# Decoder block: self-attention, cross-attention, dense MLP and expert-choice mixture of experts

A Trainium2 kernel in raw Bass, and a series of changes to it. Each change is traced through the code, then its result is given.

The kernel is written per engine, and each engine block replays one list of entries from `schedule()` through `play`, which calls a handler only where that engine has one for the entry. Attention runs in sixteen groups of four heads, eight self and eight cross; row maxima, scores, exponentials and weighted values pass between the tensor, vector, scalar and pool engines through PSUM banks and the two `prob` buffers. An MLP, a layer norm and a gate follow per batch, and then eight experts per batch gather 128 tokens each, apply two matrix products with a Gelu between them, and scatter the weighted result back. The expert stage reuses `prob[0]` for `hidden` and `prob[1]` for `xin`, and alternates most buffers on `k % 2`. Only counted semaphores order the engines: each consumer waits for the producer's count, and each producer waits for the count that shows its buffer or bank has been read.

## The inputs

The reference program's inputs, by name, type and shape:

~~~text
x: float32 [2, 512, 128]
ctx_768: float32 [2, 77, 96]
L0_attn_W_qkv: float32 [384, 128]
L0_attn_W_o: float32 [128, 128]
L0_xattn_Wq: float32 [128, 128]
L0_xattn_bq: float32 [128]
L0_xattn_Wk: float32 [96, 128]
L0_xattn_bk: float32 [128]
L0_xattn_Wv: float32 [96, 128]
L0_xattn_bv: float32 [128]
L0_xattn_W1: float32 [128, 256]
L0_xattn_b1: float32 [256]
L0_xattn_W2: float32 [256, 128]
L0_xattn_b2: float32 [128]
L0_ffn_gate_w: float32 [128, 8]
L0_ffn_w1: float32 [8, 128, 512]
L0_ffn_w2: float32 [8, 512, 128]
~~~

## The kernel

This version passes the check below. Parts that the changes do not touch are left out, as marked.

~~~python
from contextlib import ExitStack
import numpy as np
import concourse.bass as bass
from concourse import mybir
F32 = mybir.dt.float32
BF16 = mybir.dt.bfloat16
F32R = mybir.dt.float32r
ALU = mybir.AluOpType
ACT = mybir.ActivationFunctionType
AX = mybir.AxisListType
P = 128
B, S, C, H = 2, 512, 128, 16
HD = C // H
NT = S // P
M, CT = 77, 96
MP = 80
E, CAP, FF = 8, 2 * S // 8, 512
NC = FF // P
G = 4
NG = H // G
SCALE = float(np.float32(HD ** -0.5))
EPS = 1e-5
PARTS = 3
SLOT_ROWS = PARTS * PARTS * HD
ALIBI = SLOT_ROWS
MAXROW = 96
ROWS = MAXROW + 2
VW = 32
def max_units(kind):
    if kind == "cross":
        return [(t, tuple(range(G)), M) for t in range(NT)]
    return ([(3, (h,), 4 * P) for h in range(G)] + [(2, (h,), 3 * P) for h in range(G)]
            + [(1, (0, 1), 2 * P), (1, (2, 3), 2 * P), (0, (0, 1, 2, 3), P)])
# ... lines 34 to 43 left out
WEIGHT = {"score_slot": 0.85, "cross_slot": 0.85, "max": 0.6, "negmax": 1.0, "values": 0.9, "values_out": 0.6,
# ... lines 45 to 48 left out
VALUE_SLOTS = (2, 3, 5, 6, 7, 8, 9)
NEGROW_DELAY = 3
LEAD_UNITS = 6
def together(streams, requires, bank_users):
    clocks, places, order, done = [0.0] * len(streams), [0] * len(streams), [], {}
    holder = None
    while True:
        choice = None
        for i, stream in enumerate(streams):
            if places[i] == len(stream):
                continue
            entry = stream[places[i]][1]
            needs = requires.get(entry, [])
            if any(need not in done for need in needs):
                continue
            if holder and holder[0] != i and entry and entry[0] in bank_users["all"]:
                continue
            at = max([clocks[i]] + [done[need] for need in needs])
            if choice is None or at < choice[0]:
                choice = (at, i)
        if choice is None:
            break
        at, i = choice
        weight, entry = streams[i][places[i]]
        places[i] += 1
        clocks[i] = at + weight
        if entry:
            order.append(entry)
            done[entry] = clocks[i]
            if holder and holder[0] == i and entry[0] == holder[1]:
                holder = None
            if entry[0] in bank_users["held"]:
                holder = (i, bank_users["held"][entry[0]])
    assert all(p == len(stream) for p, stream in zip(places, streams))
    return order
def schedule():
    def weigh(*entries):
        return [(WEIGHT[entry[0]], entry) for entry in entries]
    def maxima(n):
        return weigh(*[("max", n, i) for i in range(len(max_units(KIND(n))))])
    def finish(n):
        return weigh(*[("values", n, j) for j in range(NT if KIND(n) == "self" else 1)], ("values_out", n)) \
            + [(WEIGHT["pause"], None)] + weigh(("output", n))
    def step(n, ahead=(), lead=0):
        entries = []
        add = entries.append
        slot = WEIGHT["score_slot" if KIND(n) == "self" else "cross_slot"]
        exp = [("scores", n, i) for i in range(len(exp_units(KIND(n))))]
        mx = [("max", m, i) for m in ahead for i in range(len(max_units(KIND(m))))][lead:]
        n_slots = max(len(exp), len(mx))
        chunks = [entry for _, entry in finish(n - 1)] if n not in FIRST else []
        for i in range(n_slots):
            if i < len(exp):
                add((slot, exp[i]))
            for _ in range(-(-len(mx) // (n_slots - i))):
                add((0 if i < len(exp) else slot, mx.pop(0)))
                m, last = entries[-1][1][1:]
                if last == len(max_units(KIND(m))) - 1:
                    add((0, ("negmax", m)))
                    pending.append([m, NEGROW_DELAY if KIND(n) == "self" else 1])
            if pending:
                pending[0][1] -= 1
                if pending[0][1] < 0:
                    add((0, ("negrow", pending.pop(0)[0])))
            if chunks and (i in VALUE_SLOTS if n_slots > 6 else i >= 1):
                add((0, chunks.pop(0)))
        entries.extend((slot / 2, c) for c in chunks)
        return entries
    def tail(b):
        return weigh(("onT", b), ("residual", b), ("sum", b), ("norm", b), ("xnT", 1, b), ("q2", b), ("q2parts", b),
                     ("q2read", b))
    def mlp(b):
        return weigh(("onT", B + b), ("hidden", b, 0), ("hidden", b, 1), ("mlp", b), ("sum", B + b),
                     ("norm", B + b), ("xnT", 2, b), ("gate", b), ("probs", b), ("choice", b))
    def selection(b):
        return weigh(*[("top", b, r) for r in range(ROUNDS)], ("slots", b), ("slotsT", b))
    def experts(b):
        first, last = b * E, (b + 1) * E
        entries = [("choose", first), ("gather", first), ("turn", first), ("choose", first + 1)]
        for k in range(first, last):
            entries.append(("experts_hidden", k))
            if k + 1 < last:
                entries.append(("gather", k + 1))
            if k + 2 < last:
                entries.append(("choose", k + 2))
            entries.append(("experts_out", k))
            if k > first:
                entries.append(("combine", k - 1))
            if k + 1 < last:
                entries.append(("turn", k + 1))
        entries += [("combine", last - 1), ("combined", b)]
        return [(WEIGHT["expert"], entry) for entry in entries]
    def beginning(n):
        return maxima(n) + weigh(("negmax", n)) + [(0, ("negrow", n))]
    pending = []
    attention = maxima(0) + weigh(("negmax", 0)) + maxima(1)[0:LEAD_UNITS]
    attention.insert(3 - LEAD_UNITS, (0, ("negrow", 0)))
    attention += step(0, [1, 2], LEAD_UNITS) + weigh(("context_keys",))
    for n in range(1, 2 * NG - 2):
        attention += step(n, [n + 2])
    attention += step(6) + step(7, [8, 9]) + step(8, [10]) + step(9, [11]) + step(10) + step(11) + finish(11)
    attention += beginning(12) + beginning(13) + step(12, [14]) + step(13, [15]) + step(14) + step(15) + finish(15)
    chains = [tail(b) + mlp(b) + selection(b) + weigh(("finish", b)) for b in range(B)]
    requires = {("onT", 0): [("output", 3)], ("onT", 1): [("output", 7)], ("max", 8, 0): [("q2read", 0)],
                ("max", 12, 0): [("q2read", 1)], ("onT", 2): [("output", 11), ("q2parts", 1)],
                ("onT", 3): [("output", 15), ("choice", 0)], ("weights", 0): [("output", 7)],
                ("choose", 0): [("slotsT", 0)], ("choose", E): [("slotsT", 1)],
                ("finish", 0): [("combined", 0)], ("finish", 1): [("combined", 1)],
                ("experts_hidden", 0): [("weights", 3)]}
    bank_users = {"held": {"residual": "sum", "mlp": "sum", "q2": "q2parts"},
                  "all": ("onT", "residual", "xnT", "q2", "hidden", "mlp", "gate", "choice", "slotsT", "finish")}
    return together([attention + experts(0) + experts(1)] + chains + [weigh(*[("weights", i) for i in range(4)])],
                    requires, bank_users)
GROUPS = [("self", b, g) for b in range(B) for g in range(NG)] + [("cross", b, g) for b in range(B) for g in range(NG)]
NGR = len(GROUPS)
ROUNDS = CAP // 8
FIRST = (0, 12)
def KIND(n):
    return GROUPS[n][0]
MX_FIRST, ST_FIRST = [0], [0]
for _kind, _, _ in GROUPS:
    MX_FIRST.append(MX_FIRST[-1] + len(max_units(_kind)))
    ST_FIRST.append(ST_FIRST[-1] + len(exp_units(_kind)))
def play(handlers):
    for what, *args in schedule():
        if what in handlers:
            handlers[what](*args)
def split(engine, link, parts, value, rest):
    link(engine.tensor_copy(parts[:, 0], value))
    link(engine.tensor_tensor(rest, value, parts[:, 0], ALU.subtract))
    link(engine.tensor_copy(parts[:, 1], rest))
    return engine.tensor_tensor(parts[:, 2], rest, parts[:, 1], ALU.subtract)
def decoder_block(nc, x, first, ctxw, late, rows, k_fixed, q_fixed, k2_fixed, mw1, mw2, out):
    MXB, STB = 3, 2
    ctx = ExitStack()
    with ctx:
        def sb(name, shape, dt=F32):
            return ctx.enter_context(nc.sbuf_tensor(name, shape, dt))
        def sem(name):
            return ctx.enter_context(nc.semaphore(name))
        def cut(tile, *widths):
            at, res = 0, []
            for w in widths:
                res.append(tile[:, at:at + w])
                at += w
            return res
        ps = [ctx.enter_context(nc.psum_tensor(f"bank{i}", [P, 512], F32)) for i in range(8)]
        mx_banks = [ps[2], ps[3], ps[7]]
# ... lines 197 to 232 left out
        on = [sb(f"on{b}", [P, NT, C]) for b in range(B)]
        onT = [sb(f"onT{b}", [P, S]) for b in range(B)]
        mw1_sb = Ks[0][:].rearrange("p h s -> p (h s)").bitcast(F32).rearrange("p (e f) -> p e f", e=E)
        mw2_sb = Ks[1][:].rearrange("p h s -> p (h s)").bitcast(F32).rearrange("p (e c n) -> p e c n", e=E, c=NC)
# ... lines 237 to 240 left out
        top8 = sb("top8", [E, 8])
        gmax = sb("gmax", [P, NT])
        gsum = sb("gsum", [P, NT])
        pr = [sb(f"pr{b}", [P, NT, E]) for b in range(B)]
        pr_rest = sb("pr_rest", [P, NT, E])
        prs = [sb(f"prs{b}", [P, PARTS, NT, E], BF16) for b in range(B)]
        xns = [sb(f"xns{b}", [P, PARTS, NT, C], BF16) for b in range(B)]
        onehot = [sb(f"onehot{i}", [P, NT, CAP], BF16) for i in range(2)]
        scatter = [sb(f"scatter{i}", [P, S], F32R) for i in range(2)]
        ys = [sb(f"ys{i}", [P, 2, C], F32R) for i in range(2)]
        slT = [sb(f"slT{b}", [P, NT, E]) for b in range(B)]
        pslot = [sb(f"pslot{i}", [P, 1]) for i in range(2)]
        combT = [oT[b] for b in range(B)]
        hidden = [prob[0][:, i * S:(i + 1) * S] for i in range(2)]
        xin = [prob[1][:, i * CAP:(i + 1) * CAP] for i in range(2)]
        q_scr = [nc.dram_tensor(f"q_scr{i}", (PARTS, HD * H, S), BF16, kind="Internal").ap() for i in range(2 * B)]
        k_scr = [nc.dram_tensor(f"k_scr{b}", (PARTS, HD * H, S), BF16, kind="Internal").ap() for b in range(B)]
        k2_scr = nc.dram_tensor("k2_scr", (PARTS, HD * H, B * MP), BF16, kind="Internal").ap()
        s_x = [sem(f"s_x{b}") for b in range(B)]
        s_first = sem("s_first")
        s_ctxw = sem("s_ctxw")
        s_late = sem("s_late")
        s_moew = sem("s_moew")
        s_const = sem("s_const")
        s_fixed = [sem(f"s_fixed{b}") for b in range(B)]
        s_fixed2 = sem("s_fixed2")
        s_vpad = sem("s_vpad")
        s_dve = sem("s_dve")
        s_pool = sem("s_pool")
        s_identb = sem("s_identb")
        s_var = sem("s_var")
# ... lines 272 to 341 left out
        def _(sp):
            ROWS_OF_PART = PARTS * HD
            HALF = H // 2
            def write_q(i):
                sp.wait_ge(s_qparts, i + 1)
                sp.dma_start(q_scr[i].rearrange("p c s -> c p s"), qparts[i % 2][:]).then_inc(s_qscr, 16)
# ... lines 348 to 357 left out
            def write_k(i, scr, width):
                sp.wait_ge(s_kparts[i], 1)
                sp.dma_start(scr.rearrange("p c s -> c p s"), kparts[i % 2][:, :, 0:width]).then_inc(s_kscr, 16)
            def read_k(i, tile, scr):
                sp.wait_ge(s_kscr, 16 * (i + 1))
                src = scr.rearrange("p (d h) s -> (p d) h s", d=HD)
                for half in range(2):
                    heads = slice(HALF * half, HALF * (half + 1))
                    for r in range(PARTS):
                        sp.dma_start(tile[ROWS_OF_PART * r:ROWS_OF_PART * (r + 1), heads], src[:, heads])\
                            .then_inc(s_kstack[i][half], 16)
# ... lines 369 to 386 left out
            read_k(1, Ks[1], k_scr[1])
            def negmax(n):
                kind, b, g = GROUPS[n]
                sp.wait_ge(s_nmT, n + 1)
                sp.dma_start(Qs[b][MAXROW:ROWS, G * g:G * g + G], nmT[n % 2][:]).then_inc(s_nmrow[n % 2], 16)
            def context_keys():
                sp.dma_start(K2s[SLOT_ROWS:ROWS], k2_fixed).then_inc(s_fixed2, 16)
                write_k(2, k2_scr, B * MP)
                read_k(2, K2s, k2_scr)
            def weights(i):
                if i == 0:
                    sp.wait_ge(s_st, ST_FIRST[B * NG])
                tile, src = ((mw1_sb, mw1), (mw2_sb, mw2))[i // 2]
                half = slice(i % 2 * (E // 2), (i % 2 + 1) * (E // 2))
                sp.dma_start(tile[:, half], src[:, half]).then_inc(s_moew, 16)
            def finish(b):
                sp.wait_ge(s_fin, b + 1)
                sp.dma_start(out.rearrange("b (t p) c -> p b t c", p=P)[:, b], x_sb[:, b]).then_inc(s_out, 16)
# ... lines 405 to 409 left out
        def _(pool):
            links = 0
            def link(ins):
                nonlocal links
                links += 1
                ins.then_inc(s_pool, 1)
                pool.wait_ge(s_pool, links)
            def rstd_of(n, b):
                pool.wait_ge(s_var, n + 1)
                pool.tensor_tensor(rstd[:, NT * b:NT * b + NT], veps[:, NT * b:NT * b + NT], neghalf[:],
                                   ALU.pow).then_inc(s_rstd, 1)
            link(pool.memset(neghalf[:], -0.5))
            pool.memset(V2s[:], 0.0).then_inc(s_vpad, 1)
            pool.memset(Vs[0][:], 0.0).then_inc(s_vpad, 1)
            rstd_of(0, 0)
            link(pool.memset(maskb[:], 0.0))
            pool.affine_select(out=maskb[:], in_=maskb[:], compare_op=ALU.is_ge, fill=-1e30, base=0,
                               pattern=[[-1, P]], channel_multiplier=1).then_inc(s_const, 1)
            pool.wait_ge(s_vpad, 2)
            pool.memset(V2s[:, :, :, HD:HD + 1], 1.0).then_inc(s_vpad, 1)
            pool.memset(Vs[0][:, :, :, HD:HD + 1], 1.0).then_inc(s_vpad, 1)
            rstd_of(1, 1)
            pool.memset(Vs[1][:], 0.0).then_inc(s_vpad, 1)
            pool.wait_ge(s_vpad, 5)
            pool.memset(Vs[1][:, :, :, HD:HD + 1], 1.0).then_inc(s_vpad, 1)
            for i, width in ((1, S), (2, B * MP)):
                pool.wait_ge(s_kfull, i + 1)
                if i == 2:
                    pool.wait_ge(s_kscr, 16)
                split(pool, link, kparts[i % 2][:, :, 0:width], full[2][:, 0:width], rest[2][:, 0:width])\
                    .then_inc(s_kparts[i], 1)
                pool.wait_ge(s_kparts[i], 1)
            link(pool.memset(ones[:], 1.0))
            def scores(n, i):
                if KIND(n) == "cross":
                    return
                at, width, blocks = exp_units("self")[i]
                pool.wait_ge(s_exp, ST_FIRST[n] + i + 1)
                nb = len(blocks)
                if nb == 1:
                    v = prob[n % 2][:, at:at + P].unsqueeze(1)
                else:
                    step = blocks[1][2]
                    v = prob[n % 2][:, at:at + S].rearrange("p (n s) -> p n s", s=P)[:, 0:step // P + 1:step // P, :]
                pool.affine_select(out=v, in_=v, compare_op=ALU.is_ge, fill=0.0, base=0,
                                   pattern=[[0, nb], [1, P]], channel_multiplier=-1).then_inc(s_causal, 1)
            def reciprocal_deviation(i):
                b = i % B
                rstd_of(B + i, b)
                if i < B:
                    if i == 0:
                        pool.wait_ge(s_late, 32)
                    pool.wait_ge(s_centred, i + 1)
                    pool.tensor_tensor(x_sb[:, b], x_sb[:, b], b2_sb.unsqueeze(1).to_broadcast([P, NT, C]), ALU.add)\
                        .then_inc(s_b2, 1)
            def split_tokens(ln, b):
                if ln == 2:
                    pool.wait_ge(s_norm, B + b + 1)
                    split(pool, link, xns[b], xn[:, b], rest[2][:].rearrange("p (t c) -> p t c", t=NT))\
                        .then_inc(s_xns, 1)
            def split_probs(b):
                pool.wait_ge(s_pr, b + 1)
                split(pool, link, prs[b], pr[b][:], pr_rest[:]).then_inc(s_prs, 1)
            play({"scores": scores, "xnT": split_tokens, "choice": split_probs,
                  "norm": reciprocal_deviation})
        @block.scalar
        def _(act):
            def copy_xnT(i, b, bank):
                act.wait_ge(s_xnTp, i + 1)
                act.copy(xnT[:, b], bank[:]).then_inc(s_xnT, 1)
            def copy_values(b):
                act.wait_ge(s_vp, b + 1)
                act.wait_ge(s_vpad, 4 + 2 * b)
                act.copy(Vs[b][:, :, :, 0:HD], v_banks[b][:].rearrange("p (t h d) -> p t h d", t=NT, d=HD))\
                    .then_inc(s_v, 1)
            def scale_queries(b):
                act.wait_ge(s_qp, b + 1)
                act.activation(full[3 * b][:], q_banks[b][:], ACT.Copy, scale=SCALE).then_inc(s_qfull, 1)
            def copy_keys(i, width):
                act.wait_ge(s_kp, i + 1)
                if i == 2:
                    act.wait_ge(s_kparts[1], 1)
                if i < B:
                    act.copy(full[1 + i][:, 0:width], k_banks[i][:, 0:width]).then_inc(s_kfull, 1)
                else:
                    act.activation(full[2][:, 0:width], k_banks[i][:, 0:width], ACT.Identity, bias=bk_sb[:, 0:1])\
# ... lines 496 to 507 left out
            def negmax_out(n):
                act.wait_ge(s_nmTp, n + 1)
                if n >= 2:
                    act.wait_ge(s_nmrow[n % 2], 16 * (n // 2))
                act.copy(nmT[n % 2][:], tp_bank[:].bitcast(BF16)[0:2 * G, 0:S]).then_inc(s_nmT, 1)
            def scores(n, i):
                rows = P if KIND(n) == "self" else M
                at, width, blocks = exp_units(KIND(n))[i]
                seq = ST_FIRST[n] + i
                act.wait_ge(s_st, seq + 1)
                if n >= 2:
                    act.wait_ge(s_pv, n - 1)
                act.activation(prob[n % 2][0:rows, at:at + width], st_banks[seq % STB][0:rows, 0:width],
                               ACT.Exp).then_inc(s_exp, 1)
            def values_out(n):
                act.wait_ge(s_pv, n + 1)
                if n >= 2:
                    act.wait_ge(s_oTp, n - 1)
                act.copy(oT[n % 2][:], pv_bank[:]).then_inc(s_oT, 1)
            def scale_tokens(i):
                b = i % B
                act.wait_ge(s_centred, i + 1)
                act.wait_ge(s_rstd, B + i + 1)
                for t in range(NT):
                    ins = act.activation(xn[:, b, t], xn[:, b, t], ACT.Copy, scale=rstd[:, NT * b + t:NT * b + t + 1])
                ins.then_inc(s_norm, 1)
            def hidden_mlp(b, j):
                act.wait_ge(s_h1p, 2 * b + j + 1)
                act.activation(h1[b][:, j], tail_bank[:], ACT.Relu, bias=b1_sb[:, j:j + 1]).then_inc(s_h1, 1)
            def gate(b):
                act.wait_ge(s_gz, b + 1)
                act.activation(pr[b][:], pr[b][:], ACT.Exp).then_inc(s_gexp, 1)
            def turn(k):
                act.wait_ge(s_turn, k + 1)
                if k >= 2:
                    act.wait_ge(s_comb, k - 1)
                act.copy(scatter[k % 2][:], turn_bank[:].bitcast(BF16)[:, 0:S]).then_inc(s_scatter, 1)
            def experts_hidden(k):
                act.wait_ge(s_hid, k + 1)
                if k >= 2:
                    act.wait_ge(s_yp, k - 1)
                act.activation(hidden[k % 2], hid_banks[k % 2][:], ACT.Gelu).then_inc(s_gelu, 1)
            def experts_out(k):
                act.wait_ge(s_yp, k + 1)
                act.wait_ge(s_pslot, k + 1)
                if k >= 2:
                    act.wait_ge(s_comb, k - 1)
                act.activation(ys[k % 2][:, 0], y_bank[:, 0:C], ACT.Copy, scale=pslot[k % 2][:, 0:1])\
                    .then_inc(s_yhi, 1)
            def gathered(b):
                act.wait_ge(s_comb, E * (b + 1))
                act.copy(combT[b][:], comb_bank[:]).then_inc(s_combT, 1)
            play({"negrow": negmax_out, "norm": scale_tokens, "combined": gathered, "scores": scores, "values_out": values_out,
                  "xnT": lambda ln, b: copy_xnT(B * ln + b, b, tail_bank), "hidden": hidden_mlp, "gate": gate,
                  "turn": turn, "experts_hidden": experts_hidden, "experts_out": experts_out})
        @block.vector
        def _(dve):
            links = 0
            def link(ins):
                nonlocal links
                links += 1
                ins.then_inc(s_dve, 1)
                dve.wait_ge(s_dve, links)
            def statistics(b):
                for t in range(NT):
                    ins = dve.bn_stats(stats[:, t], x_sb[:, b, t])
                link(ins)
                for t in range(NT):
                    ins = dve.bn_aggr(mv[:, NT * b + t], stats[:, t])
                link(ins)
                dve.tensor_scalar(veps[:, NT * b:NT * b + NT], mv[:, NT * b:NT * b + NT, 1], EPS, None, ALU.add)\
                    .then_inc(s_var, 1)
            def normalise_tokens(n, b):
                dve.wait_ge(s_rstd, n + 1)
                for t in range(NT):
                    i = NT * b + t
                    ins = dve.tensor_scalar(xn[:, b, t], x_sb[:, b, t], mv[:, i, 0:1], rstd[:, i:i + 1],
                                            ALU.subtract, ALU.mult)
                ins.then_inc(s_xn, 1)
                dve.wait_ge(s_xn, n + 1)
            def split_queries(i, value):
                if i >= B:
                    dve.wait_ge(s_qscr, 16 * (i - 1))
                split(dve, link, qparts[i % 2], value, rest[0][:]).then_inc(s_qparts, 1)
            def cross_queries(b):
                dve.wait_ge(s_qp, B + b + 1)
                dve.tensor_scalar(full[0][:], tail_bank[:], bq_sb[:, 0:1], SCALE, ALU.add, ALU.mult)\
                    .then_inc(s_q2full, 1)
                dve.wait_ge(s_q2full, b + 1)
                split_queries(B + b, full[0][:])
# ... lines 598 to 615 left out
            def maxima(n, i):
                t, heads, keys = max_units(KIND(n))[i]
                seq = MX_FIRST[n] + i
                dve.wait_ge(s_mx, seq + 1)
                bank = mx_banks[seq % MXB][:, 0:len(heads) * keys].rearrange("p (h k) -> p h k", k=keys)
                dve.tensor_reduce(nmax[n % 2][:, t, heads[0]:heads[0] + len(heads)], bank, AX.X, ALU.max,
                                  negate=True).then_inc(s_mxfree, 1)
            def negmax(n):
                dve.wait_ge(s_mxfree, MX_FIRST[n + 1])
                if n >= 2:
                    dve.wait_ge(s_nmTp, n - 1)
                link(dve.tensor_copy(nmp[n % 2][:, :, 0, :], nmax[n % 2][:]))
                dve.tensor_tensor(nmp[n % 2][:, :, 1, :], nmax[n % 2][:], nmp[n % 2][:, :, 0, :], ALU.subtract)\
                    .then_inc(s_nmp, 1)
            def output(n):
                kind, b, g = GROUPS[n]
                dve.wait_ge(s_oTp, n + 1)
# ... lines 633 to 636 left out
                dve.tensor_tensor(o, tp[:, :, :, 0:HD], rden[:].unsqueeze(3).to_broadcast([P, NT, G, HD]),
                                  ALU.mult).then_inc(s_on, 1)
                dve.wait_ge(s_on, n + 1)
            def copy_onT(i):
                dve.wait_ge(s_onTp, i + 1)
                dve.tensor_copy(onT[i % B][:], tail_bank[:]).then_inc(s_onT, 1)
            def add_residual(i, b):
                dve.wait_ge(s_resp, i + 1)
                if i >= B:
                    dve.wait_ge(s_b2, i - B + 1)
                xb = x_sb[:, b].rearrange("p t c -> p (t c)")
                dve.tensor_tensor(xb, tail_bank[:], xb, ALU.add).then_inc(s_res, 1)
                dve.wait_ge(s_res, i + 1)
                statistics(b)
                for t in range(NT):
                    ins = dve.tensor_scalar(xn[:, b, t], x_sb[:, b, t], mv[:, NT * b + t, 0:1], None, ALU.subtract)
                ins.then_inc(s_centred, 1)
            def gate(b):
                dve.wait_ge(s_gate, b + 1)
                z = tail_bank[:, 0:NT * E].rearrange("p (n e) -> p n e", e=E)
                link(dve.tensor_reduce(gmax[:], z, AX.X, ALU.max))
                dve.tensor_tensor(pr[b][:], z, gmax[:].unsqueeze(2).to_broadcast([P, NT, E]), ALU.subtract)\
                    .then_inc(s_gz, 1)
            def probs(b):
                dve.wait_ge(s_gexp, b + 1)
                link(dve.tensor_reduce(gsum[:], pr[b][:], AX.X, ALU.add))
                link(dve.reciprocal(gsum[:], gsum[:]))
                dve.tensor_tensor(pr[b][:], pr[b][:], gsum[:].unsqueeze(2).to_broadcast([P, NT, E]), ALU.mult)\
                    .then_inc(s_pr, 1)
                dve.wait_ge(s_pr, b + 1)
            def choice(b):
                dve.wait_ge(s_prT, b + 1)
                dve.tensor_copy(work[b], tail_bank[0:E, :]).then_inc(s_work, 1)
                dve.wait_ge(s_work, b + 1)
            def top(b, r):
                link(dve.max(top8[:], work[b]))
                link(dve.match_replace(work[b], top8[:], work[b], -1.0))
            def slots(b):
                link(dve.tensor_scalar(sel[b], work[b], 0.0, None, ALU.is_lt))
                link(dve.tensor_tensor_scan(slot[b], sel[b], ones[:], 0.0, ALU.add, ALU.mult))
                dve.tensor_tensor(slot[b], slot[b], sel[b], ALU.mult).then_inc(s_slot, 1)
            def slotsT(b):
                dve.wait_ge(s_slotT, b + 1)
                dve.tensor_copy(slT[b][:], tail_bank[:, 0:NT * E].rearrange("p (t n) -> p t n", t=NT)).then_inc(s_slT, 1)
                dve.wait_ge(s_slT, b + 1)
            def choose(k):
                b, e = divmod(k, E)
                if k >= 2:
                    dve.wait_ge(s_turn, k - 1)
                dve.tensor_tensor(onehot[k % 2][:], iota_sb.unsqueeze(1).to_broadcast([P, NT, CAP]),
                                  slT[b][:, :, e:e + 1].to_broadcast([P, NT, CAP]), ALU.is_equal)\
                    .then_inc(s_onehot, 1)
            def gather(k):
                dve.wait_ge(s_gather, k + 1)
                if k >= 2:
                    dve.wait_ge(s_hid, k - 1)
                bank = gather_banks[k % 2]
                dve.tensor_copy(xin[k % 2], bank[:, 0:CAP]).then_inc(s_xin, 1)
                if k >= 2:
                    dve.wait_ge(s_y, k - 1)
                dve.tensor_reduce(pslot[k % 2][:], bank[:, CAP:CAP + PARTS], AX.X, ALU.add).then_inc(s_pslot, 1)
            def experts_out(k):
                dve.wait_ge(s_yhi, k + 1)
                dve.wait_ge(s_pslot, k + 1)
                dve.scalar_tensor_tensor(ys[k % 2][:, 1], y_bank[:, 0:C], pslot[k % 2][:, 0:1], ys[k % 2][:, 0],
                                         ALU.mult, ALU.subtract).then_inc(s_y, 1)
            def finish(b):
                dve.wait_ge(s_combTp, b + 1)
                xb = x_sb[:, b].rearrange("p t c -> p (t c)")
                dve.tensor_tensor(xb, tail_bank[:], xb, ALU.add).then_inc(s_fin, 1)
            play({"max": maxima, "negmax": negmax, "output": output, "onT": copy_onT,
                  "sum": lambda i: add_residual(i, i % B),
                  "q2parts": cross_queries,
                  "gate": gate, "probs": probs,
                  "choice": choice, "top": top, "slots": slots, "slotsT": slotsT, "choose": choose,
                  "gather": gather, "experts_out": experts_out, "finish": finish})
        @block.tensor
        def _(pe):
            def transposed(bank, tiles):
                for t in range(NT):
                    src = tiles(t)
                    ins = pe.transpose(bank[0:src.shape[1], t * P:t * P + P], src, ident_sb)
                return ins
            pe.wait_ge(s_first, 16)
            for b in range(B):
                pe.wait_ge(s_xn, b + 1)
                transposed(ps[2 + b], lambda t: xn[:, b, t]).then_inc(s_xnTp, 1)
                pe.wait_ge(s_xnT, b + 1)
                pe.matmul(k_banks[b][:], wqkvT_sb[:, C:2 * C], xnT[:, b], start=True, stop=True).then_inc(s_kp, 1)
                pe.matmul(q_banks[b][:], wqkvT_sb[:, 0:C], xnT[:, b], start=True, stop=True).then_inc(s_qp, 1)
                for t in range(NT):
                    ins = pe.matmul(v_banks[b][:, t * C:(t + 1) * C], xnT[:, b, t * P:(t + 1) * P],
                                    wqkvT_sb[:, 2 * C:3 * C], start=True, stop=True)
                ins.then_inc(s_vp, 1)
# ... lines 731 to 744 left out
            def operands(n):
                kind, b, g = GROUPS[n]
                if kind == "self":
                    return Qs[b][0:ROWS, G * g:G * g + G], Ks[b][0:ROWS, G * g:G * g + G]
                return Qs[b][0:ROWS, G * g:G * g + G], K2s[0:ROWS, G * g:G * g + G, MP * b:MP * b + M]
            def max_scores(n, i):
# ... lines 751 to 773 left out
                ins.then_inc(s_mx, 1)
            def negmax(n):
                pe.wait_ge(s_nmp, n + 1)
                take("outputs", (s_nmT, n + 1))
                for t in range(NT):
                    ins = pe.transpose(tp_bank[:].bitcast(BF16)[0:2 * G, t * P:(t + 1) * P],
                                       nmp[n % 2][:, t].rearrange("p i h -> p (i h)"), identb[:])
                ins.then_inc(s_nmTp, 1)
            def scores(n, i):
                kind, b, g = GROUPS[n]
                q, k = operands(n)
# ... lines 785 to 815 left out
            users = {}
            def take(bank, user):
                if bank in users:
                    pe.wait_ge(*users[bank])
                users[bank] = user
            def output(n):
                pe.wait_ge(s_oT, n + 1)
                take("outputs", (s_on, n + 1))
                transposed(tp_bank, lambda t: oT[n % 2][:, t * P:(t + 1) * P]).then_inc(s_oTp, 1)
            def turn_on(i):
                pe.wait_ge(s_on, NG * (i + 1))
                take("tail", (s_onT, i + 1))
                transposed(tail_bank, lambda t: on[i % B][:, t]).then_inc(s_onTp, 1)
            def residual(b):
                pe.wait_ge(s_late, 32)
                pe.wait_ge(s_onT, b + 1)
                take("tail", (s_res, b + 1))
                for t in range(NT):
                    ins = pe.matmul(tail_bank[:, t * C:(t + 1) * C], onT[b][:, t * P:(t + 1) * P], woT_sb, start=True,
                                    stop=True)
                ins.then_inc(s_resp, 1)
            def turn_xn(ln, b):
                i = B * ln + b
                pe.wait_ge(s_norm, i - B + 1)
                take("tail", (s_xnT, i + 1))
                transposed(tail_bank, lambda t: xn[:, b, t]).then_inc(s_xnTp, 1)
            def q2(b):
                pe.wait_ge(s_xnT, B + b + 1)
                take("tail", (s_q2full, b + 1))
                pe.matmul(tail_bank[:], wq_sb, xnT[:, b], start=True, stop=True).then_inc(s_qp, 1)
            def hidden_mlp(b, j):
                pe.wait_ge(s_onT, B + b + 1)
                take("tail", (s_h1, 2 * b + j + 1))
                pe.matmul(tail_bank[:], w1_sb[:, j * C:(j + 1) * C], onT[b][:], start=True, stop=True).then_inc(s_h1p, 1)
            def mlp(b):
                pe.wait_ge(s_h1, 2 * b + 2)
                take("tail", (s_res, B + b + 1))
                for t in range(NT):
                    for j in range(2):
                        ins = pe.matmul(tail_bank[:, t * C:(t + 1) * C], h1[b][:, j, t * P:(t + 1) * P],
                                        w2_sb[:, j * C:(j + 1) * C], start=(j == 0), stop=(j == 1),
                                        skip_group_check=True)
                ins.then_inc(s_resp, 1)
            def gate(b):
                pe.wait_ge(s_xnT, 2 * B + b + 1)
                take("tail", (s_gz, b + 1))
                for t in range(NT):
                    ins = pe.matmul(tail_bank[:, t * E:(t + 1) * E], xnT[:, b, t * P:(t + 1) * P], gw_sb, start=True,
                                    stop=True)
                ins.then_inc(s_gate, 1)
            def choice(b):
                pe.wait_ge(s_pr, b + 1)
                take("tail", (s_work, b + 1))
                transposed(tail_bank, lambda t: pr[b][:, t]).then_inc(s_prT, 1)
            def slots(b):
                pe.wait_ge(s_slot, b + 1)
                take("tail", (s_slT, b + 1))
                for t in range(NT):
                    ins = pe.transpose(tail_bank[:, t * E:(t + 1) * E], slot[b][:, t * P:(t + 1) * P],
                                       ident_sb[0:E, 0:E])
                ins.then_inc(s_slotT, 1)
            def gather(k):
                b, e = divmod(k, E)
                pe.wait_ge(s_onehot, k + 1)
                pe.wait_ge(s_xns, b + 1)
                pe.wait_ge(s_prs, b + 1)
                if k >= 2:
                    pe.wait_ge(s_pslot, k - 1)
                bank = gather_banks[k % 2]
                for t in range(NT):
                    for i in range(PARTS):
                        pe.matmul(bank[:, 0:CAP], xns[b][:, i, t], onehot[k % 2][:, t], start=(t == 0 and i == 0),
                                  stop=(t == NT - 1 and i == PARTS - 1), skip_group_check=True)
                for t in range(NT):
                    ins = pe.matmul(bank[:, CAP:CAP + PARTS], onehot[k % 2][:, t], prs[b][:, :, t, e],
                                    start=(t == 0), stop=(t == NT - 1), skip_group_check=True)
                ins.then_inc(s_gather, 1)
            def turn(k):
                if k >= 1:
                    pe.wait_ge(s_scatter, k)
                for t in range(NT):
                    ins = pe.transpose(turn_bank[:].bitcast(BF16)[:, t * P:(t + 1) * P], onehot[k % 2][:, t],
                                       identb[:])
                ins.then_inc(s_turn, 1)
            def experts_hidden(k):
                b, e = divmod(k, E)
                if k == 0:
                    pe.wait_ge(s_moew, 64)
                pe.wait_ge(s_xin, k + 1)
                if k >= 2:
                    pe.wait_ge(s_gelu, k - 1)
                for c in range(NC):
                    ins = pe.matmul(hid_banks[k % 2][:, c * CAP:(c + 1) * CAP], mw1_sb[:, e, c * P:(c + 1) * P],
                                    xin[k % 2], start=(c == 0), stop=True, skip_group_check=True)
                ins.then_inc(s_hid, 1)
            def experts_out(k):
                b, e = divmod(k, E)
                pe.wait_ge(s_gelu, k + 1)
                if k >= 1:
                    pe.wait_ge(s_y, k)
                for c in range(NC):
                    ins = pe.matmul(y_bank[:, 0:C], hidden[k % 2][:, c * CAP:(c + 1) * CAP], mw2_sb[:, e, c],
                                    start=(c == 0), stop=(c == NC - 1))
                ins.then_inc(s_yp, 1)
            def combine(k):
                b, e = divmod(k, E)
                pe.wait_ge(s_y, k + 1)
                pe.wait_ge(s_scatter, k + 1)
                if e == 0 and b:
                    pe.wait_ge(s_combT, b)
                for i in range(2):
                    ins = pe.matmul(comb_bank[:], ys[k % 2][:, i], scatter[k % 2][:], start=(e == 0 and i == 0),
                                    stop=(e == E - 1 and i == 1))
                ins.then_inc(s_comb, 1)
            def finish(b):
                pe.wait_ge(s_combT, b + 1)
                take("tail", (s_fin, b + 1))
                transposed(tail_bank, lambda t: combT[b][:, t * P:(t + 1) * P]).then_inc(s_combTp, 1)
            play({"finish": finish, "max": max_scores, "negrow": negmax, "scores": scores, "values": values, "output": output,
                  "onT": turn_on, "residual": residual, "xnT": turn_xn, "q2": q2, "hidden": hidden_mlp, "mlp": mlp,
                  "gate": gate, "choice": choice, "slotsT": slots, "gather": gather, "turn": turn, "experts_hidden": experts_hidden,
                  "experts_out": experts_out, "combine": combine})
def bf16_parts(v):
    out = []
    for _ in range(PARTS):
        hi = (v.view(np.uint32) & np.uint32(0xFFFF0000)).view(np.float32)
        out.append((hi.view(np.uint32) >> 16).astype(np.uint16))
        v = (v - hi).astype(np.float32)
    return np.stack(out)
def fixed_rows(rows, width):
    out = np.zeros((ROWS - SLOT_ROWS, H, width), np.uint16)
    for row, bits in rows:
        out[row - SLOT_ROWS] = bits
    return out
def shape_constants():
    slopes = np.float32([(2.0 ** -0.5) ** (i + 1) for i in range(H)])
    alibi = bf16_parts(np.ascontiguousarray(-(slopes[:, None] * np.arange(S, dtype=np.float32)[None, :])))
    one = np.uint16(0x3F80)
    return {
        "k_fixed": fixed_rows([(ALIBI + i, alibi[i]) for i in range(PARTS)] + [(MAXROW, one), (MAXROW + 1, one)], S),
        "q_fixed": fixed_rows([(ALIBI + i, one) for i in range(PARTS)], S),
        "k2_fixed": fixed_rows([(MAXROW, one), (MAXROW + 1, one)], B * MP),
    }
def kernel(x, ctx_768, L0_attn_W_qkv, L0_attn_W_o, L0_xattn_Wq, L0_xattn_bq, L0_xattn_Wk, L0_xattn_bk,
# ... lines 960 to 964 left out
    def channel_first(w):
        return w.reshape(w.shape[0], H, HD).transpose(0, 2, 1).reshape(w.shape[0], C)
# ... lines 967 to 987 left out
    for name, v in data.items():
        v = np.ascontiguousarray(v)
        arrays[f"in_{name}"] = v
        t = nc.dram_tensor(f"in_{name}", v.shape, mybir.dt.from_np(v.dtype), kind="ExternalInput").ap()
        args[name] = t.bitcast(BF16) if v.dtype == np.uint16 else t
    out = nc.dram_tensor("out", (B, S, C), F32, kind="ExternalOutput").ap()
# ... lines 994 to 997 left out
~~~

## The check

Each version is built for the chip and then run in the instruction-level simulator with its race detector on. The run must end, and the outputs must be finite and agree with the reference within bounds. A version can fail by a data race (a PSUM bank conflict among them), a semaphore race, a deadlock, NaN or inf, wrong values, a read of memory that it has not written, or a refusal by the build. The simulator fills memory that was never written with NaN and refuses most reads of bytes that still belong to an earlier tile.

## Change 1, to the kernel above

This one passes the check and is taken as given; a later change starts from it.

~~~diff
--- before.py
+++ after.py
@@ -537,6 +537,11 @@
             def gate(b):
                 act.wait_ge(s_gz, b + 1)
                 act.activation(pr[b][:], pr[b][:], ACT.Exp).then_inc(s_gexp, 1)
+            def gather(k):
+                act.wait_ge(s_gather, k + 1)
+                if k >= 2:
+                    act.wait_ge(s_hid, k - 1)
+                act.copy(xin[k % 2], gather_banks[k % 2][:, 0:CAP]).then_inc(s_xin, 1)
             def turn(k):
                 act.wait_ge(s_turn, k + 1)
                 if k >= 2:
~~~

## Change 2, on top of change 1

This one passes the check and is taken as given; some later changes start from it.

~~~diff
--- before.py
+++ after.py
@@ -146,23 +146,28 @@
     attention += step(0, [1, 2], LEAD_UNITS) + weigh(("context_keys",))
     for n in range(1, 2 * NG - 2):
         attention += step(n, [n + 2])
-    attention += step(6) + step(7, [8, 9]) + step(8, [10]) + step(9, [11]) + step(10) + step(11) + finish(11)
-    attention += beginning(12) + beginning(13) + step(12, [14]) + step(13, [15]) + step(14) + step(15) + finish(15)
+    attention += step(6) + step(7) + finish(7)
+    for n in (8, 12):
+        attention += step(n, [n + 2]) + step(n + 1, [n + 3]) + step(n + 2) + step(n + 3) + finish(n + 3)
     chains = [tail(b) + mlp(b) + selection(b) + weigh(("finish", b)) for b in range(B)]
-    requires = {("onT", 0): [("output", 3)], ("onT", 1): [("output", 7)], ("max", 8, 0): [("q2read", 0)],
-                ("max", 12, 0): [("q2read", 1)], ("onT", 2): [("output", 11), ("q2parts", 1)],
+    requires = {("onT", 0): [("output", 3)], ("onT", 1): [("output", 7)], ("max", 8, 0): [("q2read", 0), ("negmax", 7)],
+                ("max", 12, 0): [("q2read", 1), ("negmax", 11)], ("onT", 2): [("output", 11), ("q2parts", 1)],
                 ("onT", 3): [("output", 15), ("choice", 0)], ("weights", 0): [("output", 7)],
                 ("choose", 0): [("slotsT", 0)], ("choose", E): [("slotsT", 1)],
                 ("finish", 0): [("combined", 0)], ("finish", 1): [("combined", 1)],
                 ("experts_hidden", 0): [("weights", 3)]}
+    for n in (8, 12):
+        requires[("scores", n, 0)] = [("negrow", n), ("negmax", n + 1)]
+        requires[("scores", n + 1, 0)] = [("negrow", n + 1)]
     bank_users = {"held": {"residual": "sum", "mlp": "sum", "q2": "q2parts"},
                   "all": ("onT", "residual", "xnT", "q2", "hidden", "mlp", "gate", "choice", "slotsT", "finish")}
-    return together([attention + experts(0) + experts(1)] + chains + [weigh(*[("weights", i) for i in range(4)])],
+    return together([attention + experts(0) + experts(1)] + chains + [weigh(*[("weights", i) for i in range(4)])]
+                    + [beginning(n) + beginning(n + 1) for n in (8, 12)],
                     requires, bank_users)
 GROUPS = [("self", b, g) for b in range(B) for g in range(NG)] + [("cross", b, g) for b in range(B) for g in range(NG)]
 NGR = len(GROUPS)
 ROUNDS = CAP // 8
-FIRST = (0, 12)
+FIRST = (0, 8, 12)
 def KIND(n):
     return GROUPS[n][0]
 MX_FIRST, ST_FIRST = [0], [0]
@@ -253,6 +258,7 @@
         combT = [oT[b] for b in range(B)]
         hidden = [prob[0][:, i * S:(i + 1) * S] for i in range(2)]
         xin = [prob[1][:, i * CAP:(i + 1) * CAP] for i in range(2)]
+        yf = [prob[1][:, 2 * CAP + i * C:2 * CAP + (i + 1) * C] for i in range(2)]
         q_scr = [nc.dram_tensor(f"q_scr{i}", (PARTS, HD * H, S), BF16, kind="Internal").ap() for i in range(2 * B)]
         k_scr = [nc.dram_tensor(f"k_scr{b}", (PARTS, HD * H, S), BF16, kind="Internal").ap() for b in range(B)]
         k2_scr = nc.dram_tensor("k2_scr", (PARTS, HD * H, B * MP), BF16, kind="Internal").ap()
@@ -470,7 +476,10 @@
             def split_probs(b):
                 pool.wait_ge(s_pr, b + 1)
                 split(pool, link, prs[b], pr[b][:], pr_rest[:]).then_inc(s_prs, 1)
-            play({"scores": scores, "xnT": split_tokens, "choice": split_probs,
+            def experts_out(k):
+                pool.wait_ge(s_yhi, k + 1)
+                pool.tensor_tensor(ys[k % 2][:, 1], yf[k % 2], ys[k % 2][:, 0], ALU.subtract).then_inc(s_y, 1)
+            play({"experts_out": experts_out, "scores": scores, "xnT": split_tokens, "choice": split_probs,
                   "norm": reciprocal_deviation})
         @block.scalar
         def _(act):
@@ -557,6 +566,7 @@
                 act.wait_ge(s_pslot, k + 1)
                 if k >= 2:
                     act.wait_ge(s_comb, k - 1)
+                act.activation(yf[k % 2], y_bank[:, 0:C], ACT.Copy, scale=pslot[k % 2][:, 0:1])
                 act.activation(ys[k % 2][:, 0], y_bank[:, 0:C], ACT.Copy, scale=pslot[k % 2][:, 0:1])\
                     .then_inc(s_yhi, 1)
             def gathered(b):
@@ -564,7 +574,7 @@
                 act.copy(combT[b][:], comb_bank[:]).then_inc(s_combT, 1)
             play({"negrow": negmax_out, "norm": scale_tokens, "combined": gathered, "scores": scores, "values_out": values_out,
                   "xnT": lambda ln, b: copy_xnT(B * ln + b, b, tail_bank), "hidden": hidden_mlp, "gate": gate,
-                  "turn": turn, "experts_hidden": experts_hidden, "experts_out": experts_out})
+                  "gather": gather, "turn": turn, "experts_hidden": experts_hidden, "experts_out": experts_out})
         @block.vector
         def _(dve):
             links = 0
@@ -686,25 +696,19 @@
                 dve.wait_ge(s_slT, b + 1)
             def choose(k):
                 b, e = divmod(k, E)
+                if e == 0:
+                    dve.wait_ge(s_slT, b + 1)
                 if k >= 2:
                     dve.wait_ge(s_turn, k - 1)
                 dve.tensor_tensor(onehot[k % 2][:], iota_sb.unsqueeze(1).to_broadcast([P, NT, CAP]),
                                   slT[b][:, :, e:e + 1].to_broadcast([P, NT, CAP]), ALU.is_equal)\
                     .then_inc(s_onehot, 1)
             def gather(k):
-                dve.wait_ge(s_gather, k + 1)
-                if k >= 2:
-                    dve.wait_ge(s_hid, k - 1)
+                dve.wait_ge(s_xin, k + 1)
                 bank = gather_banks[k % 2]
-                dve.tensor_copy(xin[k % 2], bank[:, 0:CAP]).then_inc(s_xin, 1)
                 if k >= 2:
                     dve.wait_ge(s_y, k - 1)
                 dve.tensor_reduce(pslot[k % 2][:], bank[:, CAP:CAP + PARTS], AX.X, ALU.add).then_inc(s_pslot, 1)
-            def experts_out(k):
-                dve.wait_ge(s_yhi, k + 1)
-                dve.wait_ge(s_pslot, k + 1)
-                dve.scalar_tensor_tensor(ys[k % 2][:, 1], y_bank[:, 0:C], pslot[k % 2][:, 0:1], ys[k % 2][:, 0],
-                                         ALU.mult, ALU.subtract).then_inc(s_y, 1)
             def finish(b):
                 dve.wait_ge(s_combTp, b + 1)
                 xb = x_sb[:, b].rearrange("p t c -> p (t c)")
@@ -713,8 +717,7 @@
                   "sum": lambda i: add_residual(i, i % B),
                   "q2parts": cross_queries,
                   "gate": gate, "probs": probs,
-                  "choice": choice, "top": top, "slots": slots, "slotsT": slotsT, "choose": choose,
-                  "gather": gather, "experts_out": experts_out, "finish": finish})
+                  "choice": choice, "top": top, "slots": slots, "slotsT": slotsT, "choose": choose, "gather": gather, "finish": finish})
         @block.tensor
         def _(pe):
             def transposed(bank, tiles):
~~~

## Change 3, on top of change 2

~~~diff
--- before.py
+++ after.py
@@ -889,6 +889,7 @@
                 pe.wait_ge(s_prs, b + 1)
                 if k >= 2:
                     pe.wait_ge(s_pslot, k - 1)
+                    pe.wait_ge(s_xin, k - 1)
                 bank = gather_banks[k % 2]
                 for t in range(NT):
                     for i in range(PARTS):
@@ -920,7 +921,7 @@
                 b, e = divmod(k, E)
                 pe.wait_ge(s_gelu, k + 1)
                 if k >= 1:
-                    pe.wait_ge(s_y, k)
+                    pe.wait_ge(s_yhi, k)
                 for c in range(NC):
                     ins = pe.matmul(y_bank[:, 0:C], hidden[k % 2][:, c * CAP:(c + 1) * CAP], mw2_sb[:, e, c],
                                     start=(c == 0), stop=(c == NC - 1))
~~~

The change adds a wait on `s_xin` to the tensor engine's `gather` and makes its `experts_out` wait on `s_yhi` instead of `s_y`. Two things are to be checked: whether every read of `y_bank` for `k - 1` is complete once `s_yhi` reaches `k`, and whether `s_xin` can reach `k - 1` without needing `gather(k)`.

In the version it starts from, the tensor engine's `experts_out(k)` writes `y_bank[:, 0:C]`, and the only dispatched readers are the two scalar activations of `experts_out`, into `yf[k % 2]` and `ys[k % 2][:, 0]`. The second carries `.then_inc(s_yhi, 1)`. The pool subtract reads `yf` and `ys`, both in SBUF. The Trainium skill (PSUM) states that ScalarE's queue is a strict FIFO and that an increment attached to an engine instruction fires on its completion. So `s_yhi` at `k` stands behind both reads for `k - 1`. `combine` keeps `pe.wait_ge(s_y, k + 1)`, so the sum over `ys` still follows the subtract.

`s_xin` rises once per call of the scalar `gather`. The count `k - 1` comes from `gather(k - 2)`, which needs `s_gather` at `k - 1` and, for `k >= 4`, `s_hid` at `k - 3`. The tensor engine issues `gather(k - 2)` and `experts_hidden(k - 4)` before `gather(k)`. The vector `gather(k - 2)` also waits for `s_xin` at `k - 1` before the reduce that raises `s_pslot`, so the existing `s_pslot` wait already demanded this count. Nothing new can block.

Verdict: it passes the check.

Result: the version passed the check.

## Change 4, on top of change 2

~~~diff
--- before.py
+++ after.py
@@ -709,6 +709,11 @@
                 if k >= 2:
                     dve.wait_ge(s_y, k - 1)
                 dve.tensor_reduce(pslot[k % 2][:], bank[:, CAP:CAP + PARTS], AX.X, ALU.add).then_inc(s_pslot, 1)
+            def experts_out(k):
+                dve.wait_ge(s_yhi, k + 1)
+                dve.wait_ge(s_pslot, k + 1)
+                dve.scalar_tensor_tensor(ys[k % 2][:, 1], y_bank[:, 0:C], pslot[k % 2][:, 0:1], ys[k % 2][:, 0],
+                                         ALU.mult, ALU.subtract).then_inc(s_y, 1)
             def finish(b):
                 dve.wait_ge(s_combTp, b + 1)
                 xb = x_sb[:, b].rearrange("p t c -> p (t c)")
@@ -889,6 +894,7 @@
                 pe.wait_ge(s_prs, b + 1)
                 if k >= 2:
                     pe.wait_ge(s_pslot, k - 1)
+                    pe.wait_ge(s_xin, k - 1)
                 bank = gather_banks[k % 2]
                 for t in range(NT):
                     for i in range(PARTS):
@@ -920,7 +926,7 @@
                 b, e = divmod(k, E)
                 pe.wait_ge(s_gelu, k + 1)
                 if k >= 1:
-                    pe.wait_ge(s_y, k)
+                    pe.wait_ge(s_yhi, k)
                 for c in range(NC):
                     ins = pe.matmul(y_bank[:, 0:C], hidden[k % 2][:, c * CAP:(c + 1) * CAP], mw2_sb[:, e, c],
                                     start=(c == 0), stop=(c == NC - 1))
~~~

The change defines `experts_out` in the vector block, adds an `s_xin` wait to the tensor engine's `gather`, and makes its `experts_out` wait on `s_yhi` instead of `s_y`. Two things are to be checked: whether `s_y` gets one increment per `k` from the handlers that `play` dispatches, and whether all dispatched reads of `y_bank` are complete when `s_yhi` reaches `k`.

`play` calls a handler only under `if what in handlers`. The vector dictionary ends in `"choose": choose, "gather": gather, "finish": finish})` and has no `"experts_out"` key, so the new function is never called and emits no instruction. The pool dictionary does hold `"experts_out": experts_out`, whose subtract carries `.then_inc(s_y, 1)`. With 16 `experts_out` entries, `s_y` rises 16 times, once per `k`, and `combine(k)`, which waits for `k + 1`, sees exactly the subtract that completes `ys[k % 2]`.

The dispatched reads of `y_bank` are the two scalar activations, into `yf[k % 2]` and then `ys[k % 2][:, 0]`; the `scalar_tensor_tensor` stands in the uncalled function, and the pool works on SBUF operands. ScalarE's queue is a strict FIFO and the second activation carries the `s_yhi` increment. At `s_yhi` equal to `k`, both reads for `k - 1` are over, and the tensor engine may overwrite the bank.

The added wait on `s_xin` at `k - 1` is already implied: the vector `gather(k - 2)` waits for that count before it raises `s_pslot` to `k - 1`.

Verdict: it passes the check.

Result: the version passed the check.

## Change 5, on top of change 2

~~~diff
--- before.py
+++ after.py
@@ -478,7 +478,7 @@
                 split(pool, link, prs[b], pr[b][:], pr_rest[:]).then_inc(s_prs, 1)
             def experts_out(k):
                 pool.wait_ge(s_yhi, k + 1)
-                pool.tensor_tensor(ys[k % 2][:, 1], yf[k % 2], ys[k % 2][:, 0], ALU.subtract).then_inc(s_y, 1)
+                pool.tensor_tensor(ys[k % 2][:, 1], yf[k % 2][:], ys[k % 2][:, 0], ALU.subtract).then_inc(s_y, 1)
             play({"experts_out": experts_out, "scores": scores, "xnT": split_tokens, "choice": split_probs,
                   "norm": reciprocal_deviation})
         @block.scalar
@@ -889,6 +889,7 @@
                 pe.wait_ge(s_prs, b + 1)
                 if k >= 2:
                     pe.wait_ge(s_pslot, k - 1)
+                    pe.wait_ge(s_xin, k - 1)
                 bank = gather_banks[k % 2]
                 for t in range(NT):
                     for i in range(PARTS):
@@ -920,7 +921,7 @@
                 b, e = divmod(k, E)
                 pe.wait_ge(s_gelu, k + 1)
                 if k >= 1:
-                    pe.wait_ge(s_y, k)
+                    pe.wait_ge(s_yhi, k)
                 for c in range(NC):
                     ins = pe.matmul(y_bank[:, 0:C], hidden[k % 2][:, c * CAP:(c + 1) * CAP], mw2_sb[:, e, c],
                                     start=(c == 0), stop=(c == NC - 1))
~~~

The change indexes `yf[k % 2]` with `[:]` in the pool subtract, adds an `s_xin` wait to the tensor engine's `gather`, and replaces `s_y` by `s_yhi` in its `experts_out`. Two things are to be checked: whether `yf[k % 2][:]` covers the elements that the activation wrote, and whether no engine still reads `y_bank` for `k - 1` once `s_yhi` reaches `k`.

`yf[i]` is the slice `prob[1][:, 2 * CAP + i * C:2 * CAP + (i + 1) * C]`: columns 256 to 383 for `i` 0 and 384 to 511 for `i` 1. The activation writes the whole slice from `y_bank[:, 0:C]`, 128 columns on 128 partitions, and `[:]` selects the same whole slice, so the subtract's operand is unchanged. It runs after `pool.wait_ge(s_yhi, k + 1)`. The next writer of that slice is the activation for `k + 2`, behind `s_comb` at `k + 1`; `combine(k)` gives that count only after waiting for `s_y` at `k + 1`, which the subtract raises.

`y_bank` has two readers for `k - 1`, both scalar activations, since the subtract takes `yf` and `ys` from SBUF. ScalarE's queue is a strict FIFO, and the later activation carries `.then_inc(s_yhi, 1)`. With `s_yhi` at `k`, both reads are complete before the tensor engine writes the bank for `k`.

The wait on `s_xin` at `k - 1` asks nothing new, because the vector `gather(k - 2)` waits for it before raising `s_pslot` to `k - 1`.

Verdict: it passes the check.

Result: the version passed the check.

## Change 6, on top of change 2

~~~diff
--- before.py
+++ after.py
@@ -704,7 +704,7 @@
                                   slT[b][:, :, e:e + 1].to_broadcast([P, NT, CAP]), ALU.is_equal)\
                     .then_inc(s_onehot, 1)
             def gather(k):
-                dve.wait_ge(s_xin, k + 1)
+                dve.wait_ge(s_gather, k + 1)
                 bank = gather_banks[k % 2]
                 if k >= 2:
                     dve.wait_ge(s_y, k - 1)
@@ -889,6 +889,7 @@
                 pe.wait_ge(s_prs, b + 1)
                 if k >= 2:
                     pe.wait_ge(s_pslot, k - 1)
+                    pe.wait_ge(s_xin, k - 1)
                 bank = gather_banks[k % 2]
                 for t in range(NT):
                     for i in range(PARTS):
@@ -920,7 +921,7 @@
                 b, e = divmod(k, E)
                 pe.wait_ge(s_gelu, k + 1)
                 if k >= 1:
-                    pe.wait_ge(s_y, k)
+                    pe.wait_ge(s_yhi, k)
                 for c in range(NC):
                     ins = pe.matmul(y_bank[:, 0:C], hidden[k % 2][:, c * CAP:(c + 1) * CAP], mw2_sb[:, e, c],
                                     start=(c == 0), stop=(c == NC - 1))
~~~

The change makes the vector `gather` wait on `s_gather` instead of `s_xin`, adds an `s_xin` wait to the tensor `gather`, and replaces `s_y` by `s_yhi` in the tensor `experts_out`. Two things are to be checked: whether the vector and scalar reads of one `gather_banks` bank may run unordered, and whether `s_pslot` and `s_xin` together order both reads before that bank's next matmuls.

After the tensor engine's `gather(k)` raises `s_gather` to `k + 1`, two engines read that bank: the scalar `gather` copies `gather_banks[k % 2][:, 0:CAP]`, and the vector `gather` reduces `bank[:, CAP:CAP + PARTS]`. At `k` equal to 0 neither handler has its `k >= 2` wait, so `s_gather` at 1 is the only wait in each. Both are released by the same increment, and no semaphore runs from one read to the other. The columns differ, 0 to 127 against 128 to 130, but both lie in one 2 KiB bank and on the same 128 partitions. The Trainium skill (PSUM) states that two engines on one bank and quadrant collide, a ScalarE read with a VectorE read included, whether or not the bytes overlap. This place breaks at the first expert.

The next matmuls into that bank wait for `s_pslot` and `s_xin` at `k - 1`. One count closes the vector read of `gather(k - 2)` and the other the scalar read, so reuse of the bank is ordered. That does not order the two reads against each other, and the pair is a PSUM bank race.

Verdict: it fails with a data race.

Result: the version failed with a data race.

~~~text
PsumBankConflict: PSUM bank conflict (core 0): Activation READ(bank2) and the earlier DVE READ(bank2) both use PSUM bank 2, partitions 0-31, and nothing orders them: the earlier instruction is DVE instruction #345 and engine Activation is only synchronized with DVE instructions through #344. Two engines may not access one 2048-byte PSUM bank within the same 32-partition quadrant at the same time, reads included and whether or not their bytes overlap (here partitions 0-127 on DVE and 0-127 on Activation): the bank is one single-ported RAM per partition and the hardware does not arbitrate. On trn2 the NEFF runs to completion and NRT reports TRAINIUM_NC_ERROR_TYPE_PSUM_COLLISION (NRT_EXEC_COMPLETED_WITH_ERR, code 1004), a colliding read can return corrupted data and a colliding Activation or DVE write is mostly dropped; measured for every pairing of a PE write, an Activation read or write and a DVE read or write in one block, clean across quadrants and across banks. Order the two with a semaphore wait, or put them on different banks. (neuron-cc's scheduler fences such pairs, in a pass concourse does not run; Tile serializes the accesses to each PSUM bank.)
[cut]
~~~

## Change 7, to the kernel above

~~~diff
--- before.py
+++ after.py
@@ -881,6 +881,7 @@
                 pe.wait_ge(s_prs, b + 1)
                 if k >= 2:
                     pe.wait_ge(s_pslot, k - 1)
+                    pe.wait_ge(s_xin, k - 1)
                 bank = gather_banks[k % 2]
                 for t in range(NT):
                     for i in range(PARTS):
@@ -912,7 +913,7 @@
                 b, e = divmod(k, E)
                 pe.wait_ge(s_gelu, k + 1)
                 if k >= 1:
-                    pe.wait_ge(s_y, k)
+                    pe.wait_ge(s_yhi, k)
                 for c in range(NC):
                     ins = pe.matmul(y_bank[:, 0:C], hidden[k % 2][:, c * CAP:(c + 1) * CAP], mw2_sb[:, e, c],
                                     start=(c == 0), stop=(c == NC - 1))
~~~

The change adds a wait on `s_xin` to the tensor engine's `gather` and makes its `experts_out` wait on `s_yhi` instead of `s_y`. Two things are to be checked: whether `s_xin` can reach `k - 1` before `gather(k)` runs, and whether both the scalar and the vector reads of `y_bank` for `k - 1` are complete when `s_yhi` reaches `k`.

In the vector `gather`, the `tensor_copy` that raises `s_xin` stands before the `tensor_reduce` that raises `s_pslot`. The count `k - 1` belongs to `gather(k - 2)`, which needs the tensor engine's `gather(k - 2)` and, for `k >= 4`, `experts_hidden(k - 4)`; both are issued before `gather(k)`. This wait can be met.

`y_bank` for `k - 1` has two readers: the scalar activation, which raises `s_yhi`, and the vector `scalar_tensor_tensor`, which starts behind `dve.wait_ge(s_yhi, k + 1)` and raises `s_y`. Take `k` equal to 1. When `s_yhi` becomes 1, the vector read for expert 0 is released, and so is the tensor engine's wait in `experts_out(1)`. Its other conditions, `s_gelu` at 2 and the counts taken in `experts_hidden(1)` and `gather(2)`, need no vector work later than `gather(1)` and `choose(2)`, which are queued before that read. `combine(0)`, which waits for `s_y`, follows `experts_out(1)`.

So the first matmul, with `start=(c == 0)` true, may overwrite `y_bank` while the vector engine reads it. The Trainium skill (PSUM) calls such a pair a bank collision, and the data of expert 0 may be overwritten before that read as well.

Verdict: it fails with a data race.

Result: the version failed with a data race.

~~~text
PsumBankConflict: PSUM bank conflict (core 0): PE WRITE(bank7) and the earlier DVE READ(bank7) both use PSUM bank 7, partitions 0-31, and nothing orders them: the earlier instruction is DVE instruction #351 and engine PE is only synchronized with DVE instructions through #350. Two engines may not access one 2048-byte PSUM bank within the same 32-partition quadrant at the same time, reads included and whether or not their bytes overlap (here partitions 0-127 on DVE and 0-127 on PE): the bank is one single-ported RAM per partition and the hardware does not arbitrate. On trn2 the NEFF runs to completion and NRT reports TRAINIUM_NC_ERROR_TYPE_PSUM_COLLISION (NRT_EXEC_COMPLETED_WITH_ERR, code 1004), a colliding read can return corrupted data and a colliding Activation or DVE write is mostly dropped; measured for every pairing of a PE write, an Activation read or write and a DVE read or write in one block, clean across quadrants and across banks. Order the two with a semaphore wait, or put them on different banks. (neuron-cc's scheduler fences such pairs, in a pass concourse does not run; Tile serializes the accesses to each PSUM bank.)
[cut]
~~~

## Change 8, on top of change 2

~~~diff
--- before.py
+++ after.py
@@ -566,7 +566,7 @@
                 act.wait_ge(s_pslot, k + 1)
                 if k >= 2:
                     act.wait_ge(s_comb, k - 1)
-                act.activation(yf[k % 2], y_bank[:, 0:C], ACT.Copy, scale=pslot[k % 2][:, 0:1])
+                act.activation(yf[k % 2][:], y_bank[:, 0:C], ACT.Copy, scale=pslot[k % 2][:, 0:1])
                 act.activation(ys[k % 2][:, 0], y_bank[:, 0:C], ACT.Copy, scale=pslot[k % 2][:, 0:1])\
                     .then_inc(s_yhi, 1)
             def gathered(b):
@@ -889,6 +889,7 @@
                 pe.wait_ge(s_prs, b + 1)
                 if k >= 2:
                     pe.wait_ge(s_pslot, k - 1)
+                    pe.wait_ge(s_xin, k - 1)
                 bank = gather_banks[k % 2]
                 for t in range(NT):
                     for i in range(PARTS):
@@ -920,7 +921,7 @@
                 b, e = divmod(k, E)
                 pe.wait_ge(s_gelu, k + 1)
                 if k >= 1:
-                    pe.wait_ge(s_y, k)
+                    pe.wait_ge(s_yhi, k)
                 for c in range(NC):
                     ins = pe.matmul(y_bank[:, 0:C], hidden[k % 2][:, c * CAP:(c + 1) * CAP], mw2_sb[:, e, c],
                                     start=(c == 0), stop=(c == NC - 1))
~~~

The change indexes `yf[k % 2]` with `[:]` in the scalar activation, adds an `s_xin` wait to the tensor engine's `gather`, and replaces `s_y` by `s_yhi` in its `experts_out`. Two things are to be checked: whether both activations' reads of `y_bank` are complete when `s_yhi` reaches `k`, and whether `yf[k % 2][:]` names the elements that the pool subtract reads.

`y_bank` is read for each `k` by two scalar activations, first into `yf[k % 2][:]`, then into `ys[k % 2][:, 0]` with `.then_inc(s_yhi, 1)`. ScalarE's queue is a strict FIFO, so that increment fires with the first activation already ahead of it. The pool subtract takes only SBUF operands, and no vector handler of the expert stage reads `y_bank`. With `s_yhi` at `k`, both reads for `k - 1` are complete, and the matmuls for `k` may write the bank. `combine` keeps its own wait on `s_y`, so the tensor engine still reads `ys` only after the subtract.

`yf[0]` is columns 256 to 383 of `prob[1]` and `yf[1]` columns 384 to 511. `[:]` on such a slice keeps all 128 partitions and 128 columns, the elements that the pool names as `yf[k % 2]`. `xin` occupies columns 0 to 255, so the two do not overlap. The pool reads after `s_yhi` reaches `k + 1`.

The `s_xin` wait is covered by the `s_pslot` wait beside it: the vector `gather(k - 2)` waits for `s_xin` at `k - 1` before its reduce.

Verdict: it passes the check.

Result: the version passed the check.
